# Reordering of the Vector engine's work across the attention scan's preparation phase and its first pair

A Trainium2 kernel in raw Bass, reviewed for correctness before it was run.

## The reference

~~~python
import numpy as np
import jax
import jax.numpy as jnp
def _softmax(x, axis=-1):
    return jax.nn.softmax(x, axis=axis)
def _gelu(x):
    return jax.nn.gelu(x, approximate=True)
def _silu(x):
    return jax.nn.silu(x)
def _sigmoid(x):
    return jax.nn.sigmoid(x)
def _layernorm(x, axis=-1, eps=1e-05):
    m = jnp.mean(x, axis=axis, keepdims=True)
    v = jnp.var(x, axis=axis, keepdims=True)
    return (x - m) / jnp.sqrt(v + eps)
def _scatter_add(tgt, idx, src, axis=0):
    return tgt.at[idx].add(src)
def _segment_sum(src, seg, n):
    return jax.ops.segment_sum(src, seg, n)
kernel_name = 'mk_macaron_d1_jaxref_r8_a5039a'
def setup_inputs(seed: int=0):
    np.random.seed(seed)
    _w = jnp.asarray
    def _L0_attn_setup():
        import jax, jax.numpy as jnp
        import numpy as np
        EPS = 1e-06
        def rmsnorm(x, w):
            return x * jax.lax.rsqrt(jnp.mean(x * x, axis=-1, keepdims=True) + EPS) * w
        def rope(x, freqs):
            xr = x.reshape(x.shape[:-1] + (-1, 2))
            c, s = (jnp.cos(freqs), jnp.sin(freqs))
            x0, x1 = (xr[..., 0], xr[..., 1])
            return jnp.stack([x0 * c - x1 * s, x0 * s + x1 * c], axis=-1).reshape(x.shape)
        B_, L, D = (2, 256, 256)
        Din, H, P, N = (512, 64, 64, 128)
        key = jax.random.key(seed)
        ks = jax.random.split(key, 10)
        sd = lambda fan: 1.0 / np.sqrt(fan)
        f32 = jnp.float32
        return {'x': jax.random.normal(ks[0], (B_, L, D), f32), 'Wx': (jax.random.normal(ks[1], (Din, D)) * sd(D)).astype(f32), 'Wz': (jax.random.normal(ks[2], (Din, D)) * sd(D)).astype(f32), 'WB': (jax.random.normal(ks[3], (H * N, D)) * sd(D)).astype(f32), 'WC': (jax.random.normal(ks[4], (H * N, D)) * sd(D)).astype(f32), 'Wdt': jax.random.uniform(ks[5], (H, D), f32, -0.0001, 0.0001), 'Wlam': (jax.random.normal(ks[6], (H, D)) * sd(D)).astype(f32), 'Wth': (jax.random.normal(ks[7], (H * (N // 2), D)) * sd(D)).astype(f32), 'A_log': jnp.log(jnp.linspace(1.0, N, H)).astype(f32), 'Bn_w': jnp.ones((N,), f32), 'Cn_w': jnp.ones((N,), f32), 'B_bias': jnp.ones((H, N), f32), 'C_bias': jnp.ones((H, N), f32), 'Wout': (jax.random.normal(ks[8], (D, Din)) * sd(Din)).astype(f32)}
    _L0_attn_in = _L0_attn_setup()
    def _L0_ffn_setup():
        import jax, jax.numpy as jnp
        import numpy as np
        TOP_K = 8
        key = jax.random.key(seed)
        ks = jax.random.split(key, 5)
        B, S, H, I, E = (1, 256, 256, 96, 64)
        scale = 0.02
        return {'hidden_states': jax.random.normal(ks[0], (B, S, H), jnp.float32), 'Wr': jax.random.normal(ks[1], (E, H), jnp.float32) * scale, 'Wg': jax.random.normal(ks[2], (E, H, I), jnp.float32) * scale, 'Wu': jax.random.normal(ks[3], (E, H, I), jnp.float32) * scale, 'Wd': jax.random.normal(ks[4], (E, I, H), jnp.float32) * scale}
    _L0_ffn_in = _L0_ffn_setup()
    _d = {'L0_attn_x': _L0_attn_in['x'], 'L0_attn_Wx': _L0_attn_in['Wx'], 'L0_attn_Wz': _L0_attn_in['Wz'], 'L0_attn_WB': _L0_attn_in['WB'], 'L0_attn_WC': _L0_attn_in['WC'], 'L0_attn_Wdt': _L0_attn_in['Wdt'], 'L0_attn_Wlam': _L0_attn_in['Wlam'], 'L0_attn_Wth': _L0_attn_in['Wth'], 'L0_attn_A_log': _L0_attn_in['A_log'], 'L0_attn_Bn_w': _L0_attn_in['Bn_w'], 'L0_attn_Cn_w': _L0_attn_in['Cn_w'], 'L0_attn_B_bias': _L0_attn_in['B_bias'], 'L0_attn_C_bias': _L0_attn_in['C_bias'], 'L0_attn_Wout': _L0_attn_in['Wout'], 'L0_ffn_Wr': _L0_ffn_in['Wr'], 'L0_ffn_Wg': _L0_ffn_in['Wg'], 'L0_ffn_Wu': _L0_ffn_in['Wu'], 'L0_ffn_Wd': _L0_ffn_in['Wd']}
    _x0 = _d['L0_attn_x']
    _d['L0_attn_x'] = jax.random.normal(jax.random.fold_in(jax.random.key(seed), 1), (4, 512, 256), dtype=_x0.dtype)
    del _x0
    return _d
def reference(L0_attn_x, L0_attn_Wx, L0_attn_Wz, L0_attn_WB, L0_attn_WC, L0_attn_Wdt, L0_attn_Wlam, L0_attn_Wth, L0_attn_A_log, L0_attn_Bn_w, L0_attn_Cn_w, L0_attn_B_bias, L0_attn_C_bias, L0_attn_Wout, L0_ffn_Wr, L0_ffn_Wg, L0_ffn_Wu, L0_ffn_Wd):
    def _L0_attn_ref(x, Wx, Wz, WB, WC, Wdt, Wlam, Wth, A_log, Bn_w, Cn_w, B_bias, C_bias, Wout):
        import jax, jax.numpy as jnp
        import numpy as np
        EPS = 1e-06
        def rmsnorm(x, w):
            return x * jax.lax.rsqrt(jnp.mean(x * x, axis=-1, keepdims=True) + EPS) * w
        def rope(x, freqs):
            xr = x.reshape(x.shape[:-1] + (-1, 2))
            c, s = (jnp.cos(freqs), jnp.sin(freqs))
            x0, x1 = (xr[..., 0], xr[..., 1])
            return jnp.stack([x0 * c - x1 * s, x0 * s + x1 * c], axis=-1).reshape(x.shape)
        B_, L, D = x.shape
        H = A_log.shape[0]
        N = B_bias.shape[1]
        Din = Wx.shape[0]
        P = Din // H
        xp = x @ Wx.T
        z = x @ Wz.T
        Bm = (x @ WB.T).reshape(B_, L, H, N)
        Cm = (x @ WC.T).reshape(B_, L, H, N)
        Bm = rmsnorm(Bm, Bn_w) + B_bias
        Cm = rmsnorm(Cm, Cn_w) + C_bias
        dt = jax.nn.softplus(x @ Wdt.T)
        lam = jax.nn.sigmoid(x @ Wlam.T)
        theta = (x @ Wth.T).reshape(B_, L, H, N // 2)
        theta_cumsum = jnp.cumsum(theta * dt[..., None], axis=1)
        Bm = rope(Bm, theta_cumsum)
        Cm = rope(Cm, theta_cumsum)
        xh = xp.reshape(B_, L, H, P)
        A = -jnp.exp(A_log)
        alpha = jnp.exp(dt * A)
        beta = (1.0 - lam) * dt * alpha
        gamma = lam * dt
        def step(carry, inputs):
            h, B_prev, x_prev = carry
            Bt, Ct, xt, at, bt, gt = inputs
            h = at[..., None, None] * h + jnp.einsum('bh,bhn,bhp->bhnp', bt, B_prev, x_prev) + jnp.einsum('bh,bhn,bhp->bhnp', gt, Bt, xt)
            yt = jnp.einsum('bhn,bhnp->bhp', Ct, h)
            return ((h, Bt, xt), yt)
        h0 = jnp.zeros((B_, H, N, P), x.dtype)
        carry0 = (h0, jnp.zeros((B_, H, N), x.dtype), jnp.zeros((B_, H, P), x.dtype))
        seq = (Bm.transpose(1, 0, 2, 3), Cm.transpose(1, 0, 2, 3), xh.transpose(1, 0, 2, 3), alpha.transpose(1, 0, 2), beta.transpose(1, 0, 2), gamma.transpose(1, 0, 2))
        _, ys = jax.lax.scan(step, carry0, seq)
        y = ys.transpose(1, 0, 2, 3).reshape(B_, L, H * P)
        y = y * jax.nn.silu(z)
        return y @ Wout.T
    def _L0_ffn_ref(hidden_states, Wr, Wg, Wu, Wd):
        import jax, jax.numpy as jnp
        import numpy as np
        TOP_K = 8
        B, S, H = hidden_states.shape
        E = Wr.shape[0]
        T = B * S
        x = hidden_states.reshape(T, H)
        logits = jnp.einsum('th,eh->te', x, Wr)
        probs = jax.nn.softmax(logits.astype(jnp.float32), axis=-1)
        w, idx = jax.lax.top_k(probs, TOP_K)
        w = w / jnp.sum(w, axis=-1, keepdims=True)
        w = w.astype(x.dtype)
        combine = jnp.zeros((T, E), x.dtype).at[jnp.arange(T)[:, None], idx].add(w)
        gate = jnp.einsum('th,ehi->eti', x, Wg)
        up = jnp.einsum('th,ehi->eti', x, Wu)
        h = jax.nn.silu(gate) * up
        out = jnp.einsum('eti,eih,te->th', h, Wd, combine)
        return out.reshape(B, S, H)
    x = L0_attn_x
    x = x + 0.5 * _L0_ffn_ref(_layernorm(x, axis=-1), L0_ffn_Wr, L0_ffn_Wg, L0_ffn_Wu, L0_ffn_Wd)
    x = x + _L0_attn_ref(_layernorm(x, axis=-1), L0_attn_Wx, L0_attn_Wz, L0_attn_WB, L0_attn_WC, L0_attn_Wdt, L0_attn_Wlam, L0_attn_Wth, L0_attn_A_log, L0_attn_Bn_w, L0_attn_Cn_w, L0_attn_B_bias, L0_attn_C_bias, L0_attn_Wout)
    x = x + 0.5 * _L0_ffn_ref(_layernorm(x, axis=-1), L0_ffn_Wr, L0_ffn_Wg, L0_ffn_Wu, L0_ffn_Wd)
    return x
_drawn_inputs = setup_inputs
def setup_inputs(seed=0):
    import zlib
    import numpy as np
    out = dict(_drawn_inputs(seed))
    spreads = {'L0_attn_Bn_w': (1.0, 0.6),
     'L0_attn_Cn_w': (1.0, 0.6),
     'L0_attn_B_bias': (1.0, 0.2),
     'L0_attn_C_bias': (1.0, 0.2)}
    factors = {'L0_attn_Wdt': 64.0,
     'L0_attn_Wth': 3.48,
     'L0_ffn_Wr': 8.0,
     'L0_ffn_Wg': 8.0,
     'L0_ffn_Wu': 8.0,
     'L0_ffn_Wd': 8.0}
    for name, (base, spread) in spreads.items():
        noise = np.random.default_rng([zlib.crc32(name.encode()), seed]).standard_normal(out[name].shape)
        drawn = base * np.exp(spread * noise) if base else spread * noise
        out[name] = jnp.asarray(drawn.astype(out[name].dtype))
    for name, factor in factors.items():
        out[name] = (out[name] * factor).astype(out[name].dtype)
    return out
~~~

## The kernel before

This version passed the check below.

Parts that the change does not touch are left out, as marked.

~~~python
from contextlib import ExitStack, nullcontext
import numpy as np
import concourse.bass as bass
from concourse import mybir
F32 = mybir.dt.float32
F32R = mybir.dt.float32r
I32, U32 = mybir.dt.int32, mybir.dt.uint32
ALU = mybir.AluOpType
ACT = mybir.ActivationFunctionType
AX_X = mybir.AxisListType.X
P = 128
BATCH, SEQ, D = 4, 512, 256
SG = 2
KD = D // P
NE, NI, TOPK = 64, 96, 8
TT = SEQ // P
RT = SG * TT
NH2 = BATCH // SG
NRB = 2 * NE
LB = NRB + NE
HEAD = NE // 2
RING = 5
NXG, NWD, NYS = 3, 4, 3
NI2 = 2 * NI
SLOTS = LB * P
NH, HP, NS = 64, 8, 128
NP = NH // 2
CL = 64
NC = SEQ // CL
DIN = NH * HP
KI = DIN // P
UN = 4
PW = 2 * HP
ENDW = 2 * HP * NC
ROWW = 2 * SEQ + ENDW
BCW, THW = 4 * KD * P, KD * P
ATW = BCW + THW
EPS_LN, EPS_NORM = 1e-5, 1e-6
MAGIC = 12582912.0
TWO_PI = 6.283185
class Signal:
    def __init__(self, every, ctx, nc, name, ahead=0, unit=1):
        self.sem, self.first, self.unit = ctx.enter_context(nc.semaphore(name)), 1 + ahead, unit
# ... lines 44 to 54 left out
def build(nc, x_in, w_gu, w_down, w_router, w_att, w_x, w_z, w_dtl, w_dth, a_log, w_out, bias_in, norm_w_in,
          rank_in, ident_in, cst_in, out):
    with ExitStack() as ctx:
# ... lines 58 to 64 left out
        def sb_in(c):
            return lambda name, shape, dt=F32: c.enter_context(nc.sbuf_tensor(name, shape, dt))
        psum = lambda name, shape: ctx.enter_context(nc.psum_tensor(name, shape, F32))
# ... lines 68 to 80 left out
        CST = {}
# ... lines 82 to 131 left out
        xd, yd = (nc.dram_tensor(n, [SLOTS, D], F32, kind="Internal").ap() for n in ("xd", "yd"))
        watt_dram = nc.dram_tensor("watt_dram", [NP, P, 2, ATW], F32R, kind="Internal").ap().bitcast(F32)
# ... lines 134 to 164 left out
        HALF = SEQ // 2
        stdr = sb("stdr", [100, HALF])[:, :]
        NORM_ROWS = [slice(28, 36), slice(92, 100)]
# ... lines 168 to 188 left out
        row_dram = nc.dram_tensor("row_dram", [NP, 2, ROWW], F32, kind="Internal").ap()
        rr_dram = [nc.dram_tensor(f"rr_dram{i}", [8, SEQ], F32, kind="Internal").ap() for i in range(2)]
# ... lines 191 to 219 left out
        LN_TILES = [(xc, sq, xn, xh, xl, std, rstd, bank[2], bank[3]),
# ... lines 221 to 270 left out
        CHAIN = 50
# ... lines 272 to 430 left out
        GI = {0: 0, 2: 1, 3: 2}
# ... lines 432 to 489 left out
        def blocks_pe(e, c):
            B = c * LB
# ... lines 492 to 545 left out
        def blocks_act(e, c):
            B = c * LB
# ... lines 548 to 571 left out
        def blocks_dve(e, c):
            B = c * LB
# ... lines 574 to 600 left out
        LATE = 10
        by_four = lambda a, m: a[4 * P * m:4 * P * (m + 1), :].rearrange("(p b) d -> p (b d)", b=4)
        def blocks_sp(e, c):
            B = c * LB
# ... lines 605 to 756 left out
        e_wbh, e_wbs, e_thh, e_ths = (ev(n) for n in "e_wbh e_wbs e_thh e_ths".split())
        is_first = lambda b: isinstance(b, int) and b == 0
        pair_of = lambda a, q: a[q] if isinstance(q, int) else a[bass.ds(q, 1)].rearrange(
            "a p w -> (a p) w" if len(a.shape) == 3 else "a p h w -> (a p) h w")
# ... lines 761 to 769 left out
        W = [bank[4], bank[5], bank[6], bank[7]]
        XBANK = [bank[0], bank[1]]
        SSB, YB = bank[2], bank[3]
# ... lines 773 to 777 left out
        def prep_pe(e, b, r):
            def inner(t):
                for k in range(KD):
                    ins = e.matmul(xbanks[t][:, :], xn[:, k, t * P:(t + 1) * P], wx_sb[:, k, :], start=k == 0, stop=k == KD - 1)
                ins.then_inc(e_p2.sem, 1)
            e.wait_ge(a_aw.sem, a_aw.at(6 * (b + 1)))
            for k in range(KD):
                ins = e.matmul(W[0][0:NH, :], wdth_sb[:, k, :], xn[:, k, 0:SEQ], start=k == 0, stop=k == KD - 1)
            for s in range(2):
                for t in range(TT):
                    for k in range(KD):
                        ins = e.matmul(W[1 + s][:, t * P:(t + 1) * P], xn[:, k, t * P + s:(t + 1) * P + s], wdtl_sb[:, k, :],
                                       start=k == 0, stop=k == KD - 1)
            ins.then_inc(e_p1.sem, 1)
            e.wait_ge(e_xl.sem, e_xl.at(KD * (b + 1)))
            first = None if is_first(b) else (b - 1) * (NP // 2) + 1
            A_pe(e, b * NP, 0, first, [0, 1, 2])
            unread(e, bank[2][:, :], 16)
            A_pe(e, b * NP, 0, first, [3])
            A_pe(e, b * NP + 1, 1, first, [0, 1])
            ss_pe(e, b * NP, 0)
            A_pe(e, b * NP + 1, 1, first, [2, 3])
            inner(0)
            e.wait_ge(e_p4.sem, e_p4.at(b + 1))
            e.nop(nofuse=True)
            for k in range(NC):
                ins = e.matmul(W[2][CL:P, k * CL:(k + 1) * CL], dect[:, k * CL:(k + 1) * CL], ident[0:NH, 0:NH],
                               start=True, stop=True)
            ins.then_inc(e_p5.sem, 1)
            ss_pe(e, b * NP + 1, 1)
            inner(1)
            e.wait_ge(e_pd.sem, e_pd.at(b * PREP_STEPS + 3))
            e.wait_ge(e_p3.sem, e_p3.at(2 * b + 2))
            T_pe(e, b * NP, 0, first)
            inner(2)
            inner(3)
            A_pe(e, b * NP + 2, 2, None if is_first(b) else (b - 1) * (NP // 2) + 2)
        def prep_act(e, b):
            for i in range(2 if is_first(b) else 0):
                wb_high_act(e, i, i, None)
                th_high_act(e, i, i, None)
            e.wait_ge(e_p1.sem, e_p1.at(b + 1))
            parts = ((sp_e[0:NH, 0, :], W[0][0:NH, :]), (tok(sp_e, 1), steps_of(0)), (tok(sp_e, 2), steps_of(1)))
            for s in range(2):
                ins = e.activation(lamk[:, s], tail_of(s), ACT.Sigmoid)
            ins.then_inc(e_p3.sem, 1)
            for o, i in parts:
                ins = e.activation(o, i, ACT.Abs)
            ins.then_inc(e_pc.sem, 1)
            A_act(e, b * NP, 0, [0])
            e.wait_ge(e_pc.sem, e_pc.at(6 * b + 1))
            e.activation(hm(sp_e), hm(sp_e), ACT.Exp, scale=-1.0)
            e.activation(tm(sp_e), tm(sp_e), ACT.Exp, scale=-1.0).then_inc(e_pc.sem, 1)
            e.activation(neg_a[:, :], neg_a[:, :], ACT.Exp).then_inc(e_pc.sem, 1)
            A_act(e, b * NP, 0, [1])
            e.wait_ge(e_pc.sem, e_pc.at(6 * b + 3))
            e.activation(neg_a[:, :], neg_a[:, :], ACT.Copy, scale=-1.0).then_inc(e_pc.sem, 1)
            e.wait_ge(e_pu.sem, e_pu.at(b + 1))
            e.activation(hm(sp_l), hm(sp_u), ACT.Ln)
            e.activation(tm(sp_l), tm(sp_u), ACT.Ln).then_inc(e_pc.sem, 1)
            A_act(e, b * NP, 0, [2, 3])
            e.wait_ge(e_pc.sem, e_pc.at(6 * b + 5))
            e.wait_ge(e_p6.sem, e_p6.at(b + 1))
            e.activation(alpha, dth, ACT.Exp, scale=neg_a[:, 0:1]).then_inc(e_pc.sem, 1)
            A_act(e, b * NP + 1, 1, [0, 1])
            A_act(e, b * NP + 1, 1, [2, 3])
            R_act(e, b * (NP // 2))
            e.wait_ge(e_p5.sem, e_p5.at(b + 1))
            src = W[2][CL:P, :].rearrange("p (k a q) -> p k q a", k=NC, a=2)
            e.activation(decay_t[CL:P, :, :, :], src, ACT.Copy).then_inc(e_p3.sem, 1)
            if is_first(b):
                wb_high_act(e, 2, 0, 1)
        PREP_STEPS = 12
        e_pd, e_pu, e_p6 = ev("e_pd"), ev("e_pu"), ev("e_p6")
        sp_e, sp_u, sp_l = rot[1][:, 0:2, :], rot[1][:, 2:4, :], btr
        hm, tm = (lambda a: a[0:NH, 0, :]), (lambda a: a[:, 1, :])
        tok = lambda a, s: a[:, 1, (s - 1) * TT * NH:s * TT * NH].rearrange("p (t n) -> p t n", t=TT)
        steps_of = lambda s: W[1 + s][:, :].rearrange("p (t n) -> p t n", t=TT)[:, :, 0:NH]
        tail_of = lambda s: W[1 + s][:, :].rearrange("p (t n) -> p t n", t=TT)[:, :, NH:]
        def prep_dve(e, b):
            n = [0]
            def step(ins):
                ins.then_inc(e_pd.sem, 1)
                n[0] += 1
                e.wait_ge(e_pd.sem, e_pd.at(b * PREP_STEPS + n[0]))
            starts = lambda a: a.rearrange("p (k c) -> p k c", k=NC)[:, :, 0:1]
            e.memset(one[:, :], 1.0)
            for i in range(2 if is_first(b) else 0):
                wb_low_dve(e, i, i)
                th_low_dve(e, i, i)
            e.wait_ge(e_pc.sem, e_pc.at(6 * b + 2))
            for part in (hm, tm):
                ins = e.tensor_scalar(part(sp_u), part(sp_e), 1.0, None, ALU.add)
            ins.then_inc(e_pu.sem, 1)
            e.wait_ge(e_pu.sem, e_pu.at(b + 1))
            for part in (hm, tm):
                ins = e.scalar_tensor_tensor(part(sp_e), part(sp_u), 1.0, part(sp_e), ALU.subtract, ALU.subtract)
            step(ins)
            e.wait_ge(e_pc.sem, e_pc.at(6 * b + 5))
            for part in (hm, tm):
                ins = e.tensor_tensor(part(sp_l), part(sp_l), part(sp_e), ALU.subtract)
            step(ins)
            e.scalar_tensor_tensor(dth, W[0][0:NH, :], 0.0, sp_l[0:NH, 0, :], ALU.max, ALU.add).then_inc(e_p6.sem, 1)
            for s in range(2):
                ins = e.scalar_tensor_tensor(dtk[:, s], steps_of(s), 0.0, tok(sp_l, s + 1), ALU.max, ALU.add)
            step(ins)
            e.wait_ge(e_pc.sem, e_pc.at(6 * b + 6))
            step(e.tensor_copy(alpha0, alpha))
            step(e.memset(starts(alpha0), 0.0))
            step(e.tensor_tensor(alpha, alpha, alpha0, ALU.subtract))
            step(e.tensor_tensor_scan(dect, alpha0, alpha, 0.0, ALU.mult, ALU.add))
            e.tensor_copy(hrow[:, 0:SEQ], dth)
            e.tensor_copy(hrow[:, SEQ:2 * SEQ], alpha0)
            end_rows = hrow[:, 2 * SEQ:ROWW].rearrange("p (c k) -> p c k", k=NC)
            e.memset(end_rows[:, :, 0:2], 0.0)
            ends = dect.rearrange("p (k c) -> p k c", k=NC)[:, 1:NC - 1, CL - 1]
            e.tensor_copy(end_rows[:, :, 2:NC], ends.unsqueeze(1).to_broadcast([NH, 2 * HP, NC - 2])).then_inc(e_p4.sem, 1)
            e.tensor_tensor(gam, lamk[:, 0], dtk[:, 0], ALU.mult)
            step(e.tensor_scalar(oml, lamk[:, 1], -1.0, 1.0, ALU.mult, ALU.add))
            step(e.tensor_tensor(dlt, oml, dtk[:, 1], ALU.mult))
            step(e.tensor_tensor(coef, gam, dlt, ALU.add))
            step(e.tensor_scalar(cinv[:, :, :], coef, 1e-30, None, ALU.max))
            step(e.reciprocal(cinv[:, :, :], cinv[:, :, :]))
            e.tensor_tensor(rho[:, :, :].rearrange("p n t -> p t n"), cinv[:, :, :], gam, ALU.mult)
            assert n[0] == PREP_STEPS
            wide = lambda a, t: a[:, t, :].unsqueeze(2).to_broadcast([P, NH, HP])
            for t in range(TT):
                if t == 2 and is_first(b):
                    wb_low_dve(e, 2, 0)
                if t == 2:
                    R_dve(e, b * (NP // 2))
                e.wait_ge(e_p2.sem, e_p2.at(TT * b + t + 1))
                src = xbanks[t][:, :].rearrange("p (n d) -> p n d", n=NH)
                ins = e.tensor_tensor(x1[:, :, t, :], src, wide(coef, t), ALU.mult)
            ins.then_inc(e_x12.sem, 1)
            e.wait_ge(e_x12.sem, e_x12.at(b + 1))
            e.memset(st[:, :], 0.0)
            e.memset(YB[CL:P, 0:2 * PW], 0.0).then_inc(e_z0.sem, 1)
        e_x12, e_z0 = ev("e_x12"), ev("e_z0")
        def wb_load_sp(e, b, q, j):
            if is_first(b):
                e.wait_ge(e_wbs.sem, e_wbs.at(q))
                e.nop(nofuse=True)
                e.dma_start(wb_raw[:, :], pair_of(w_att, q)[:, 0:BCW]).then_inc(a_wbr.sem, 16)
            else:
                e.dma_start(wb[j % 2][:, :, :].bitcast(F32), pair_of(watt_dram, q)[:, :, 0:BCW]).then_inc(a_wb[j % 2].sem, 16)
        def th_load_sp(e, b, q, j):
            if is_first(b):
                e.wait_ge(e_ths.sem, e_ths.at(q))
                e.nop(nofuse=True)
                e.dma_start(th_raw[:, :], pair_of(w_att, q)[:, BCW:]).then_inc(a_thr.sem, 16)
            else:
                e.dma_start(th[j % 2][:, :, :].bitcast(F32), pair_of(watt_dram, q)[:, :, BCW:]).then_inc(a_th[j % 2].sem, 16)
        def wb_store_sp(e, q, j):
            e.wait_ge(e_wbs.sem, e_wbs.at(q + 1))
            e.nop(nofuse=True)
            e.dma_start(pair_of(watt_dram, q)[:, :, 0:BCW], wb[j % 2][:, :, :].bitcast(F32)).then_inc(a_wst[j % 2].sem, 16)
        def th_store_sp(e, q, j):
            e.wait_ge(e_ths.sem, e_ths.at(q + 1))
            e.nop(nofuse=True)
            e.dma_start(pair_of(watt_dram, q)[:, :, BCW:], th[j % 2][:, :, :].bitcast(F32)).then_inc(a_tst[j % 2].sem, 16)
        def wb_high_act(e, q, j, stored):
            e.wait_ge(a_wbr.sem, a_wbr.at(q + 1))
            e.nop(nofuse=True)
            if stored is not None:
                e.wait_ge(e_pj.sem, e_pj.at(4 * (q - 1)))
                e.nop(nofuse=True)
                e.wait_ge(a_wst[j % 2].sem, a_wst[j % 2].at(stored))
                e.nop(nofuse=True)
            e.activation(wb[j % 2][:, 0, :], wb_raw[:, :], ACT.Copy).then_inc(e_wbh.sem, 1)
        def wb_low_dve(e, q, j):
            e.wait_ge(e_wbh.sem, e_wbh.at(q + 1))
            e.tensor_tensor(wb[j % 2][:, 1, :], wb_raw[:, :], wb[j % 2][:, 0, :].bitcast(F32), ALU.subtract).then_inc(e_wbs.sem, 1)
        def th_high_act(e, q, j, stored):
            e.wait_ge(a_thr.sem, a_thr.at(q + 1))
            e.nop(nofuse=True)
            if stored is not None:
                e.wait_ge(e_th.sem, e_th.at(q - 1))
                e.nop(nofuse=True)
                e.wait_ge(a_tst[j % 2].sem, a_tst[j % 2].at(stored))
                e.nop(nofuse=True)
            e.activation(th[j % 2][:, 0, :], th_raw[:, :], ACT.Copy).then_inc(e_thh.sem, 1)
        def th_low_dve(e, q, j):
            e.wait_ge(e_thh.sem, e_thh.at(q + 1))
            e.tensor_tensor(th[j % 2][:, 1, :], th_raw[:, :], th[j % 2][:, 0, :].bitcast(F32), ALU.subtract).then_inc(e_ths.sem, 1)
        def attn_load_sp(e, b):
            wb_load_sp(e, b, 0, 0)
            th_load_sp(e, b, 0, 0)
            for dst, src in ((wx_sb, w_x), (wdtl_sb, w_dtl), (wdth_sb, w_dth),
                             (bias, bias_in), (norm_w, norm_w_in), (neg_a, a_log)):
                e.dma_start(dst[:], src).then_inc(a_aw.sem, 16)
            if is_first(b):
                wb_store_sp(e, 0, 0)
                th_store_sp(e, 0, 0)
            wb_load_sp(e, b, 1, 1)
            th_load_sp(e, b, 1, 1)
        def early_sp(e, b):
            if is_first(b):
                wb_store_sp(e, 1, 1)
                wb_load_sp(e, b, 2, 0)
                th_store_sp(e, 1, 1)
                wb_store_sp(e, 2, 0)
                wb_load_sp(e, b, 3, 1)
            else:
                for i in range(2):
                    e.wait_ge(e_pj.sem, e_pj.at(4 * (b * NP + 1 + i)))
                    e.nop(nofuse=True)
                    wb_load_sp(e, b, 2 + i, i)
        def prep_sp(e, b):
            e.wait_ge(e_p4.sem, e_p4.at(b + 1))
            e.nop(nofuse=True)
            for a in range(2):
                r = slice(a * NP, (a + 1) * NP)
                e.dma_start(row_dram[:, a, 0:SEQ], hrow[r, 0:SEQ]).then_inc(a_roww.sem, 16)
                e.dma_start(row_dram[:, a, 2 * SEQ:ROWW], hrow[r, 2 * SEQ:ROWW]).then_inc(a_roww.sem, 16)
                for kp in range(2):
                    dst = row_dram[:, kp, SEQ + a * (SEQ // 2):SEQ + (a + 1) * (SEQ // 2)]
                    s4 = hrow[r, SEQ:2 * SEQ].rearrange("p (t k c) -> p t k c", t=TT, k=2)
                    e.dma_start(dst.rearrange("q (t c) -> q t c", t=TT), s4[:, :, kp, :]).then_inc(a_roww.sem, 16)
            R_sp1(e, b * (NP // 2))
            e.wait_ge(a_roww.sem, a_roww.at(8 * (b + 1)))
            e.nop(nofuse=True)
            dt_sp(e, 0, 0)
            al_sp(e, 0, 0)
            R_sp2(e, b * (NP // 2), 0)
            dt_sp(e, 1, 1)
            R_sp3(e, b * (NP // 2), 0)
            end_sp(e, 0, 0)
            al_sp(e, 1, 1)
            end_sp(e, 1, 1)
        def row_sp(e, dst, q, cols, sem):
            for a in range(2):
                src = row_dram[q] if isinstance(q, int) else row_dram[bass.ds(q, 1)].rearrange("a r w -> (a r) w")
                half = slice(CL * a, CL * a + CL)
                e.dma_start(dst[half, :], src[a:a + 1, cols].to_broadcast([CL, cols.stop - cols.start])).then_inc(sem, 16)
        def dt_sp(e, q, j):
            row_sp(e, dt_bc[j % 2], q, slice(0, SEQ), a_dt[j % 2].sem)
        def al_sp(e, q, j):
            row_sp(e, al_bc[j % 2], q, slice(SEQ, 2 * SEQ), a_al[j % 2].sem)
        def end_sp(e, q, j):
            row_sp(e, end_bc[j % 4], q, slice(2 * SEQ, ROWW), a_end[j % 4].sem)
        def T_pe(e, m, j, cnt):
            if cnt is None:
                e.wait_ge(e_ths.sem, e_ths.at(m + 1))
            else:
                e.wait_ge(a_th[j % 2].sem, a_th[j % 2].at(cnt))
            e.wait_ge(e_nfr.sem, e_nfr.at(m))
            split_matmul(e, W[2][:, :], [(pair_w(th[j % 2], 0, k), xpair[k]) for k in range(KD)], True, True).then_inc(e_th.sem, 1)
        def T_dve1(e, m, j, cnt):
            e.wait_ge(e_th.sem, e_th.at(m + 1))
            e.wait_ge(a_dt[j % 2].sem, a_dt[j % 2].at(2 * cnt))
            e.scalar_tensor_tensor(W[2][:, :], W[2][:, :], float(1 / (2 * np.pi)), dt_bc[j % 2][:, :], ALU.mult, ALU.mult).then_inc(e_tu.sem, 1)
            e.wait_ge(e_tu.sem, e_tu.at(m + 1))
            e.wait_ge(e_nfr.sem, e_nfr.at(m))
            e.tensor_tensor_scan(cum[:, :], ones, W[2][:, :], 0.0, ALU.mult, ALU.add).then_inc(e_cum.sem, 1)
        def T_dve2(e, m, j):
            e.wait_ge(e_rnd.sem, e_rnd.at(m + 1))
# ... lines 1035 to 1134 left out
        def F_dve3(e, n, j, q, types):
# ... lines 1136 to 1140 left out
            X, R = xbc[j], rot[j % 2]
# ... lines 1142 to 1147 left out
        def F_pool(e, n, j, types):
            R = rot[j % 2]
# ... lines 1150 to 1176 left out
        def G_pe(e, p, j):
            R = rot[j % 2]
# ... lines 1179 to 1211 left out
        def K2_pe(e, p, j):
# ... lines 1213 to 1216 left out
            S = st_in.rearrange("p (o d k) -> p o k d", o=2, d=HP)
# ... lines 1218 to 1264 left out
        def in_turn(j, first, last):
            T = not (last and j == UN - 1)
            A = not last or j == 0
            SS = not last or j <= 1
            RG = j % 2 == 1 and not (last and j == 3)
            K = not (first and j == 0)
            return T, A, SS, RG, K
        def turn_pe(e, b, it, first, last):
            N, Q, NB = b * NP + it * UN, it * UN, NP // UN
            for j in range(UN):
                n, q, p, jp = N + j, Q + j, N + j - 1, (j - 1) % UN
                T, A, SS, RG, K = in_turn(j, first, last)
                ac = None if is_first(b) else (b - 1) * (NP // 2) + it * 2 + (j + 3) // 2 + 1
                tc = None if is_first(b) else (b - 1) * (NP // 2) + it * 2 + (j + 2) // 2 + 1
                Y = not (first and j < 2)
                if SS:
# ... lines 1281 to 1305 left out
        def turn_act(e, b, it, first, last):
            N, Q, NB = b * NP + it * UN, it * UN, NP // UN
            for j in range(UN):
                n, q, p, jp = N + j, Q + j, N + j - 1, (j - 1) % UN
                T, A, SS, RG, K = in_turn(j, first, last)
# ... lines 1311 to 1331 left out
                if RG:
                    e.activation(std[:, 0:1], half_pi[:, 0:1], ACT.Sin)
                if is_first(b) and not last:
                    wb_high_act(e, q + 4, j, it * 2 + j // 2 + 2)
                if is_first(b) and not (last and j >= 1):
                    th_high_act(e, q + 3, j + 1, it * 2 + (j + 1) // 2 + 1)
                if A:
                    A_act(e, n + 3, j + 3, [2, 3], behind_transposes)
        def turn_pool(e, b, it, first, last):
            N, Q, NB = b * NP + it * UN, it * UN, NP // UN
            for j in range(UN):
                n, q, p, jp = N + j, Q + j, N + j - 1, (j - 1) % UN
                T, A, SS, RG, K = in_turn(j, first, last)
# ... lines 1345 to 1348 left out
                    scatter_turn_pool(e, b, n, q, it, j)
                D_pool(e, n, j)
                if T:
                    e.wait_ge(e_xcc.sem, e_xcc.at(n + 1))
                    e.nop(nofuse=True)
                    own_pool(e, n + 1, q + 1)
                F_pool(e, n, j, [0])
                F_pool(e, n, j, [1])
        def turn_dve(e, b, it, first, last):
            N, Q, NB = b * NP + it * UN, it * UN, NP // UN
            for j in range(UN):
                n, q, p, jp = N + j, Q + j, N + j - 1, (j - 1) % UN
                T, A, SS, RG, K = in_turn(j, first, last)
                gm = b * (NP // 2) + it * 2 + j // 2
                if T:
                    T_dve1(e, n + 1, j + 1, b * (NP // 2) + it * 2 + (j + 1) // 2 + 1)
                F_dve2(e, n, j, b * (NP // 2) + it * 2 + j // 2 + 1)
                if T:
                    T_dve2(e, n + 1, j + 1)
                if K:
                    K_dve1(e, p, jp)
                if j % 2 == 1 and not (first and j == 1):
                    Y_dve(e, n - 2, q - 3, b * (NP // 2) + it * 2 + (j - 3) // 2, n + 1 + T)
                F_dve1(e, n, j, b * NB + it + 1)
                if RG:
                    R_dve(e, gm + 1)
                F_dve3(e, n, j, q, [0])
                F_dve3(e, n, j, q, [1])
                if gathers(b):
                    gather_turn_dve(e, b, n, q, it, j)
                if is_first(b) and not last:
                    wb_low_dve(e, q + 4, j)
                if is_first(b) and not (last and j >= 1):
                    th_low_dve(e, q + 3, j + 1)
                if K:
                    K_dve2(e, p, jp, b * NB + it + (j > 0))
        def turn_sp(e, b, it, first, last):
            N, Q, NB = b * NP + it * UN, it * UN, NP // UN
            for j in range(UN):
                n, q, p, jp = N + j, Q + j, N + j - 1, (j - 1) % UN
                T, A, SS, RG, K = in_turn(j, first, last)
                gm = b * (NP // 2) + it * 2 + j // 2
                if is_first(b) and not (last and j >= 1):
                    wb_store_sp(e, q + 3, j + 1)
                if is_first(b) and not last:
                    wb_load_sp(e, b, q + 4, j)
                if is_first(b) and not (last and j >= 2):
                    th_store_sp(e, q + 2, j)
                if not (last and j >= 2):
                    e.wait_ge(e_tu.sem, e_tu.at(n + 1))
                    e.nop(nofuse=True)
                    dt_sp(e, q + 2, j + 2)
                    e.wait_ge(e_H.sem, e_H.at(n - 1))
                    e.nop(nofuse=True)
                    end_sp(e, q + 2, j + 2)
                if not (last and j >= 1):
                    e.wait_ge(e_th.sem, e_th.at(n + 2))
                    e.nop(nofuse=True)
                    th_load_sp(e, b, q + 3, j + 1)
                if not last:
                    e.wait_ge(e_pj.sem, e_pj.at(4 * (n + 3)))
                    e.nop(nofuse=True)
                    if not is_first(b):
                        wb_load_sp(e, b, q + 4, j)
                if RG:
                    R_sp1(e, gm + 1)
                if not (last and j >= 2):
                    e.wait_ge(e_D.sem, e_D.at(n + 1))
                    e.nop(nofuse=True)
                    al_sp(e, q + 2, j + 2)
                if RG:
                    R_sp2(e, gm + 1, (j // 2 + 1) % 2)
                    R_sp3(e, gm + 1, (j // 2 + 1) % 2)
        def pairs_pe(e, b):
            N, NB, G = b * NP, NP // UN, b * (NP // 2)
            e.wait_ge(e_x12.sem, e_x12.at(b + 1))
            e.wait_ge(e_z0.sem, e_z0.at(b + 1))
            T_pe(e, N + 1, 1, None if is_first(b) else (b - 1) * (NP // 2) + 1)
            turn_pe(e, b, 0, True, False)
            with e.Fori(1, NB - 1) as it:
                turn_pe(e, b, it, False, False)
            turn_pe(e, b, NB - 1, False, True)
            p, j = N + NP - 1, UN - 1
            Y_pe(e, p - 1, j - 1, (b + 1) * (NP // 2) - 1)
            G_pe(e, p, j)
            tr_pe(e, p, j, 0, 0)
            z_pe(e, b, 2)
            tr_pe(e, p, j, 1, 0)
            unread(e, SSB[:, :], 2)
            K2_pe(e, p, j)
            z_pe(e, b, 3)
            Y_pe(e, p, j, 0)
        def pairs_act(e, b):
            N, NB, G = b * NP, NP // UN, b * (NP // 2)
            T_act2(e, N, 0)
            A_act(e, N + 2, 2, [0, 1])
            T_act3(e, N, 0)
            if is_first(b):
                th_high_act(e, 2, 0, 1)
                wb_high_act(e, 3, 1, 1)
            A_act(e, N + 2, 2, [2, 3])
            e.wait_ge(e_x12.sem, e_x12.at(b + 1))
            XP_act(e, N, 0, 0)
            turn_act(e, b, 0, True, False)
            with e.Fori(1, NB - 1) as it:
                turn_act(e, b, it, False, False)
            turn_act(e, b, NB - 1, False, True)
            p, j = N + NP - 1, UN - 1
            K_act(e, p, j, 0, 0)
            z_act(e, b, 2)
            K_act(e, p, j, 1, 0)
            z_act(e, b, 3)
        def pairs_pool(e, b):
            N, NB, G = b * NP, NP // UN, b * (NP // 2)
            if gathers(b):
                e.memset(acc4, 0.0).then_inc(e_az.sem, 1)
            e.wait_ge(e_x12.sem, e_x12.at(b + 1))
            e.nop(nofuse=True)
            own_pool(e, N, 0)
            turn_pool(e, b, 0, True, False)
            with e.Fori(1, NB - 1) as it:
                turn_pool(e, b, it, False, False)
            turn_pool(e, b, NB - 1, False, True)
        def pairs_dve(e, b):
            N, NB, G = b * NP, NP // UN, b * (NP // 2)
            T_dve1(e, N, 0, G + 1)
            T_dve2(e, N, 0)
            if is_first(b):
                th_low_dve(e, 2, 0)
            if is_first(b):
                wb_low_dve(e, 3, 1)
            turn_dve(e, b, 0, True, False)
            with e.Fori(1, NB - 1) as it:
                turn_dve(e, b, it, False, False)
            turn_dve(e, b, NB - 1, False, True)
            p, j = N + NP - 1, UN - 1
            K_dve1(e, p, j)
            K_dve2(e, p, j, (b + 1) * NB)
            Y_dve(e, p, NP - 2, (b + 1) * (NP // 2) - 1, N + NP)
        def pairs_sp(e, b):
            N, NB, G = b * NP, NP // UN, b * (NP // 2)
            e.wait_ge(e_th.sem, e_th.at(N + 1))
            e.nop(nofuse=True)
            th_load_sp(e, b, 2, 0)
            turn_sp(e, b, 0, True, False)
            with e.Fori(1, NB - 1) as it:
                turn_sp(e, b, it, False, False)
            turn_sp(e, b, NB - 1, False, True)
            e.wait_ge(e_t.sem, e_t.at(2 * (N + NP - 3)))
            e.nop(nofuse=True)
            e.dma_start(wz_sb, w_z).then_inc(a_tw.sem, 16)
            e.dma_start(wo_sb, w_out).then_inc(a_tw.sem, 16)
            if is_first(b):
                for i in range(2):
                    e.wait_ge(a_wst[i].sem, a_wst[i].at(NP // 2))
                    e.wait_ge(a_tst[i].sem, a_tst[i].at(NP // 2))
        def z_pe(e, b, f):
            e.wait_ge(a_tw.sem, a_tw.at(2 * (b + 1)))
            if f == 0:
                e.wait_ge(e_X.sem, e_X.at(4 * (b + 1) * NP))
            else:
                e.wait_ge(e_sz.sem, e_sz.at(KI * b + f))
            for k in range(KD):
                ins = e.matmul(XBANK[1][:, :], wz_sb[:, k, f * P:(f + 1) * P], xn[:, k, 0:SEQ], start=k == 0, stop=k == KD - 1)
            ins.then_inc(e_z.sem, 1)
        def z_act(e, b, f):
            e.wait_ge(e_ssm.sem, e_ssm.at((b + 1) * NP))
            e.wait_ge(e_z.sem, e_z.at(KI * b + f + 1))
            e.activation(silu_z[f], XBANK[1][:, :], ACT.Silu).then_inc(e_sz.sem, 1)
        def tail_pe(e, b):
            e.wait_ge(e_sz.sem, e_sz.at(KI * (b + 1)))
            unread(e, SSB[:, :], 6)
            e.wait_ge(e_yev.sem, e_yev.at((b + 1) * (NP // 2)))
            for f in range(KI):
                for t in range(TT):
                    ins = e.transpose(bank[f][:, t * P:(t + 1) * P], ysb[:, t, f * P:(f + 1) * P], ident[:, :])
                ins.then_inc(e_yT.sem, 1)
            if gathers(b):
                tokens_pe(e, b)
            unread(e, bank[5][:, :], 5)
            e.wait_ge(e_gt.sem, e_gt.at(KI * (b + 1)))
            for m in range(KD):
                for f in range(KI):
                    ins = e.matmul(bank[4 + m][:, :], wo_sb[:, f, m * P:(m + 1) * P], gated[:, f, :], start=f == 0, stop=f == KI - 1)
                ins.then_inc(e_o.sem, 1)
        def tail_dve(e, b, s):
            e.wait_ge(e_Y.sem, e_Y.at((b + 1) * NP))
            for f in range(KI):
                e.wait_ge(e_sz.sem, e_sz.at(KI * b + f + 1))
                e.wait_ge(e_yT.sem, e_yT.at(KI * b + f + 1))
                e.tensor_tensor(gated[:, f, :], silu_z[f], bank[f][:, :], ALU.mult).then_inc(e_gt.sem, 1)
            if gathers(b):
                tokens_dve(e, b)
            for m in range(KD):
                e.wait_ge(e_o.sem, e_o.at(KD * b + m + 1))
                e.tensor_tensor(stream(s)(m), stream(s)(m), bank[4 + m][:, :], ALU.add)
        NCONST = 4
        LNF = NH2 * SG
        ln_run = lambda scan: LNF if scan < SG else LNF + SG
        seq_of = lambda a, n: a[n:n + 1, :, :, :].rearrange("a p k t -> (a p) k t")
        block = ctx.enter_context(nc.Block())
        def start_signals(e, n):
            for v in signals[n::5]:
                if v.first:
                    e.sem_inc(v.sem, v.first)
        @block.tensor
        def _(e):
            start_signals(e, 0)
            pe_regs.extend(e.alloc_register(f"pe_owner{i}") for i in range(4))
            e.wait_ge(a_const.sem, a_const.at(NCONST))
            e.wait_ge(e_init.sem, e_init.at(3))
            e.wait_ge(a_x.sem, a_x.at(BATCH))
            ffn_pe(e, 0, 0)
            end_phase(e, 0)
            for scan in range(SG + 1):
                if scan == SG:
                    route_pe(e, NH2, 0, LNF + SG)
                    end_phase(e, SG + 1)
                with (nullcontext(scan) if scan < SG else e.Fori(SG, BATCH)) as b:
                    layernorm_pe(e, b + ln_run(scan), [stream(b)], True)
                    unread(e, bank[6][:, :], 3)
                    e.wait_ge(e_xn.sem, e_xn.at(KD * (b + ln_run(scan) + 1)))
                    prep_pe(e, b, b + ln_run(scan))
                    pairs_pe(e, b)
                    tail_pe(e, b)
                    end_phase(e, b + 1 + scan // SG, 18)
            ffn_pe(e, 1, LNF + BATCH)
            end_phase(e, BATCH + 2)
        @block.scalar
        def _(e):
            start_signals(e, 1)
            e.wait_ge(a_const.sem, a_const.at(NCONST))
            e.activation(before[:, :], rank_raw[:, 0:P], ACT.Copy)
            e.activation(every[:, :], rank_raw[:, P:2 * P], ACT.Copy)
            e.activation(col[:, :], rank_raw[:, 2 * P:], ACT.Copy).then_inc(e_init.sem, 1)
            e.wait_ge(e_init.sem, e_init.at(3))
            ffn_act(e, 0, 0)
            end_phase(e, 0)
            for scan in range(SG + 1):
                if scan == SG:
                    route_act(e, NH2, 0, LNF + SG)
                    end_phase(e, SG + 1)
                with (nullcontext(scan) if scan < SG else e.Fori(SG, BATCH)) as b:
                    layernorm_act(e, b + ln_run(scan), [stream(b)], b)
                    prep_act(e, b)
                    pairs_act(e, b)
                    end_phase(e, b + 1 + scan // SG)
            ffn_act(e, 1, LNF + BATCH)
            end_phase(e, BATCH + 2)
        @block.gpsimd
        def _(e):
            start_signals(e, 2)
            e.memset(mean_w[:, :], 1.0 / D)
            e.memset(xn[:, :, SEQ:], 0.0)
# ... lines 1603 to 1668 left out
def arrays_of(a):
# ... lines 1670 to 1680 left out
    nw = np.concatenate([np.tile(a[w].reshape(NS // 2, 2), (2, 1)) for w in ("L0_attn_Bn_w", "L0_attn_Cn_w")], axis=1)
# ... lines 1682 to 1686 left out
    head = p[:, None] // CL == np.tile(np.arange(2), 2)[None]
# ... lines 1688 to 1710 left out
def kernel(**inputs):
# ... lines 1712 to 1715 left out
    args = [nc.dram_tensor(n, v.shape, mybir.dt.from_np(v.dtype), kind="ExternalInput").ap() for n, v in arrays.items()]
    out = nc.dram_tensor("out_x", (BATCH, P, KD, SEQ), F32, kind="ExternalOutput").ap()
# ... lines 1718 to 1722 left out
~~~

## The change

The change starts the rotary-angle chain of a scan's first pair sooner. The scaling by dt and the cumulative sum now run in `prep_dve`, between the second and third x tiles, as soon as the theta matmul is available. ScalarE can then begin rounding for pair 0 while VectorE finishes the x tiles. To clear the way, the low-part split of the third pair's B/C weights moves from the preparation phase into `pairs_dve`, after `T_dve2`.

~~~diff
--- before.py
+++ after.py
@@ -901,12 +901,11 @@
             e.tensor_tensor(rho[:, :, :].rearrange("p n t -> p t n"), cinv[:, :, :], gam, ALU.mult)
             assert n[0] == PREP_STEPS
             wide = lambda a, t: a[:, t, :].unsqueeze(2).to_broadcast([P, NH, HP])
             for t in range(TT):
-                if t == 2 and is_first(b):
-                    wb_low_dve(e, 2, 0)
                 if t == 2:
                     R_dve(e, b * (NP // 2))
+                    T_dve1(e, b * NP, 0, b * (NP // 2) + 1)
                 e.wait_ge(e_p2.sem, e_p2.at(TT * b + t + 1))
                 src = xbanks[t][:, :].rearrange("p (n d) -> p n d", n=NH)
                 ins = e.tensor_tensor(x1[:, :, t, :], src, wide(coef, t), ALU.mult)
             ins.then_inc(e_x12.sem, 1)
@@ -1470,11 +1469,11 @@
                 turn_pool(e, b, it, False, False)
             turn_pool(e, b, NB - 1, False, True)
         def pairs_dve(e, b):
             N, NB, G = b * NP, NP // UN, b * (NP // 2)
-            T_dve1(e, N, 0, G + 1)
             T_dve2(e, N, 0)
             if is_first(b):
+                wb_low_dve(e, 2, 0)
                 th_low_dve(e, 2, 0)
             if is_first(b):
                 wb_low_dve(e, 3, 1)
             turn_dve(e, b, 0, True, False)
~~~

## The check

The check is the build for the chip, then a run in the instruction-level simulator with its race detector on. The run must end, and the outputs must be finite and agree with the reference within bounds. The ways it can end:

A. it passes
B. a data race: two accesses to the same memory (SBUF, PSUM or DRAM) that nothing orders, a PSUM bank conflict among them
C. a semaphore race: a wait that different increments can meet, or an increment or clear that is not ordered with a wait and can change what the wait sees
D. deadlock or hang: instructions wait on each other for ever, whether the build finds the cycle, the simulator stops, or the run times out
E. NaN or inf turns up in an output or on the way
F. wrong values: finite, but they differ from the reference by more than the check allows
G. a read of memory that was never written or still holds another tile's data, or an access out of bounds
H. the build refuses the kernel: no space, an operand or instruction that the hardware rules do not allow, or a check of the builder such as low-precision accumulation
I. the chip stops the program with an error

## The review, before the run

**PE against the moved T_dve1.** `T_dve1` waits for `e_th` at m+1. `prep_pe` issues `T_pe(e, b * NP, 0, first)` after `inner(1)` and before `inner(2)`. VectorE has already finished its twelve prep steps and the `e_p4` increment by the time it reaches `T_dve1`. `T_pe` also needs `e_p3.at(2 * b + 2)`, which ScalarE gives after `R_act` and the decay copy, before its `wb_high_act(e, 2, 0, 1)`. There is no cycle between PE, ACT and DVE here.

**W[2].** `T_pe` overwrites the transposed decay only after `e_p3` shows that ACT has read it. `inner(2)` and `inner(3)` already followed `T_pe` on PE with theta live in W[2], so their banks cannot be W[2]. The in-place scaling and the scan are ordered by `e_th` and `e_tu`. Safe.

**cum.** It is guarded by `e.wait_ge(e_nfr.sem, e_nfr.at(m))`, unchanged. Nothing visible between the old and new position touches it.

**Counts.** `e_tu`, `e_cum`, `e_wbs` and `e_ths` receive the same number of increments as before. wb splits still run in the order 0, 1, 2, 3, and th splits in the order 0, 1, 2. The arguments agree: `b * (NP // 2) + 1` equals the old `G + 1`.

**Scans with b > 0.** `early_sp` waits only on `e_pj`, which does not depend on the moved instructions. `prep_sp` then reaches `dt_sp(e, 0, 0)`, which needs `e_p4` and the row stores, plus whatever `R_sp1` waits for. `R_dve` still precedes `T_dve1`, so a later `R_sp2` can be fed. Fine.

**Scan 0, the SP queue.** This place deserves the least trust. `T_dve1` waits for `a_dt[j % 2].at(2 * cnt)`, with j=0 and cnt=1. That means both DMAs of `dt_sp(e, 0, 0)`, which SP issues inside `prep_sp`.

Before `prep_sp`, SP should run `early_sp`. Its first-scan branch contains `wb_store_sp(e, 2, 0)`, which waits for `e_wbs.at(3)`. `wb_load_sp(e, b, 3, 1)` waits for the same value because `wb_raw` is a single buffer.

The third `e_wbs` increment comes only from `wb_low_dve(e, 2, 0)`. The first two come from the `range(2)` loop at the start of `prep_dve`.

- Old order on VectorE: tiles 0 and 1, `wb_low_dve(2)`, `R_dve`, tiles 2 and 3, `T_dve1`. The split needs only `e_wbh` at 3. ACT gives that from SP's earlier `wb_load_sp(e, b, 2, 0)`, the first pair's projections and the store of slot 0. SP gets its third `e_wbs` and moves on to `prep_sp`.
- New order: tiles 0 and 1, `R_dve`, `T_dve1`, tiles 2 and 3, `T_dve2`, `wb_low_dve(2)`. VectorE waits at `T_dve1` for `a_dt[0]`. SP waits in `early_sp` for `e_wbs` at 3, which sits behind that `T_dve1`.

The result is a closed loop: SP `wb_store_sp(2)` → DVE `wb_low_dve(2)` → DVE `T_dve1` → SP `dt_sp(0)` → SP `wb_store_sp(2)`. `R_dve` may block even sooner if it needs `R_sp1`, which is also in `prep_sp`. Each queue is in order, so nothing can step around it.

**Is early_sp really ahead of prep_sp?** The SP block is not shown. With the opposite order, the old kernel's `wb_low_dve(2)` would wait for weights loaded after all of `prep_sp`. `R_dve` stood behind that split, and `R_sp2`/`R_sp3` in `prep_sp` very likely publish `R_dve`'s result. The old kernel would then have hung, yet it passed. The later-scan branch of `early_sp` waits only for the projections of pairs 0 and 1, which fits a place ahead of `prep_sp` but does not prove it.

**Numerics, shapes, dtypes.** No operand changes. `dt_bc`, `ones` and the weight buffers are used as before.

Chances: A 7%, B 2%, C 1%, D 87%, E 0.5%, F 1%, G 1%, H 0.3%, I 0.2%.

Forecast: D

## The result

The version deadlocked.

~~~text
DeadlockException: Deadlock detected!
simulate(): machine quiescent with 5 timeline(s) still parked — deadlock:
  core 0 I-17577: parked on SemWait { wait: SyncWait { sync_type: semaphore, id: 206, ant_name: Some("e_cum"), wait_mode: sem_ge_imm, wait_value: Some(2), wait_reg: None }, receive_overhead_ns: 4 }
  core 0 I-22282: parked on SemWait { wait: SyncWait { sync_type: semaphore, id: 245, ant_name: Some("e_x12"), wait_mode: sem_ge_imm, wait_value: Some(2), wait_reg: None }, receive_overhead_ns: 8 }
  core 0 I-26055: parked on SemWait { wait: SyncWait { sync_type: semaphore, id: 175, ant_name: Some("a_r1"), wait_mode: sem_ge_imm, wait_value: Some(33), wait_reg: None }, receive_overhead_ns: 11 }
  core 0 I-32445: parked on SemWait { wait: SyncWait { sync_type: semaphore, id: 201, ant_name: Some("e_wbs"), wait_mode: sem_ge_imm, wait_value: Some(4), wait_reg: None }, receive_overhead_ns: 0 }
  core 0 I-5024: parked on SemWait { wait: SyncWait { sync_type: semaphore, id: 201, ant_name: Some("e_wbs"), wait_mode: sem_ge_imm, wait_value: Some(4), wait_reg: None }, receive_overhead_ns: 12 }
  Core 0: SP waits for DVE, DVE waits for SP.
  The program has branches, so an instruction said to be still to come may never run.
  Core 0: SP is stuck at I-32445 (EventSemaphore, just before kernel.py:933): e_wbs (Sem201) is 3 and must be >= 4. DVE I-26075 (TensorTensor, kernel.py:949) would add 1, but comes 12 instructions after I-26055, where DVE is stuck; 9 more instructions would add to it.
  Core 0: DVE is stuck at I-26055 (EventSemaphore, just before kernel.py:1091): a_r1 (Sem175) is 1 and must be >= 33. SP I-32464 (DMACopy, kernel.py:1099) would add 16, but comes 15 instructions after I-32445, where SP is stuck; 35 more instructions would add to it.
  Core 0: PL is stuck at I-22282 (EventSemaphore, just before kernel.py:1161): e_x12 (Sem245) is 1 and must be >= 2. DVE I-26066 (TensorTensor, kernel.py:910) would add 1, but comes 7 instructions after I-26055, where DVE is stuck; 2 more instructions would add to it.
  Core 0: ACT is stuck at I-17577 (EventSemaphore, just before kernel.py:1040): e_cum (Sem206) is 1 and must be >= 2. DVE I-26062 (TensorScalarPtr, kernel.py:1031) would add 1, but comes 5 instructions after I-26055, where DVE is stuck; 35 more instructions would add to it.
  Core 0: PE is stuck at I-5024 (EventSemaphore, just before kernel.py:51): e_wbs (Sem201) is 3 and must be >= 4. DVE I-26075 (TensorTensor, kernel.py:949) would add 1, but comes 12 instructions after I-26055, where DVE is stuck; 9 more instructions would add to it.
~~~

## The repair

A later version passed the same check. Against the failing version:

~~~diff
--- before.py
+++ after.py
@@ -896,18 +896,20 @@
             step(e.tensor_scalar(oml, lamk[:, 1], -1.0, 1.0, ALU.mult, ALU.add))
             step(e.tensor_tensor(dlt, oml, dtk[:, 1], ALU.mult))
             step(e.tensor_tensor(coef, gam, dlt, ALU.add))
             step(e.tensor_scalar(cinv[:, :, :], coef, 1e-30, None, ALU.max))
             step(e.reciprocal(cinv[:, :, :], cinv[:, :, :]))
             e.tensor_tensor(rho[:, :, :].rearrange("p n t -> p t n"), cinv[:, :, :], gam, ALU.mult)
             assert n[0] == PREP_STEPS
             wide = lambda a, t: a[:, t, :].unsqueeze(2).to_broadcast([P, NH, HP])
             for t in range(TT):
+                if t == 2 and is_first(b):
+                    wb_low_dve(e, 2, 0)
                 if t == 2:
                     R_dve(e, b * (NP // 2))
                     T_dve1(e, b * NP, 0, b * (NP // 2) + 1)
                 e.wait_ge(e_p2.sem, e_p2.at(TT * b + t + 1))
                 src = xbanks[t][:, :].rearrange("p (n d) -> p n d", n=NH)
                 ins = e.tensor_tensor(x1[:, :, t, :], src, wide(coef, t), ALU.mult)
             ins.then_inc(e_x12.sem, 1)
             e.wait_ge(e_x12.sem, e_x12.at(b + 1))
             e.memset(st[:, :], 0.0)
@@ -1466,19 +1468,18 @@
             own_pool(e, N, 0)
             turn_pool(e, b, 0, True, False)
             with e.Fori(1, NB - 1) as it:
                 turn_pool(e, b, it, False, False)
             turn_pool(e, b, NB - 1, False, True)
         def pairs_dve(e, b):
             N, NB, G = b * NP, NP // UN, b * (NP // 2)
             T_dve2(e, N, 0)
             if is_first(b):
-                wb_low_dve(e, 2, 0)
                 th_low_dve(e, 2, 0)
             if is_first(b):
                 wb_low_dve(e, 3, 1)
             turn_dve(e, b, 0, True, False)
             with e.Fori(1, NB - 1) as it:
                 turn_dve(e, b, it, False, False)
             turn_dve(e, b, NB - 1, False, True)
             p, j = N + NP - 1, UN - 1
             K_dve1(e, p, j)
~~~

## Which parts matter

Each of these was run through the same check:

- only the part of the repair at lines 905 to 905 (from `if t == 2:`) of the failing version: failed with a data race ("RaceCondition: Single-core race (core 0) / WRITE(wb0) without proper synchronization with prior op READ(wb0) which is PE instruction #1472, but this WRITE is only synchronized with PE instructions through #1470. / Prior Instruction I-5026 :  PE Matmult out=[dt.float32@bank0_set:[[512, 128], [1, 512]]] in=[dt.float32r@xh_set:[[1024, 128], [1, 512]], dt.float32r@wb0_set+1024:[[2048, 128], [1, 128]]] start_tensor_calc=False stop_tensor_calc=False tile_size=(128, 128) tile_position=(0, 0) ")
- only the part of the repair at lines 1475 to 1475 (from `wb_low_dve(e, 2, 0)`) of the failing version: deadlocked, as before

## Why

The fault is where `wb_low_dve(e, 2, 0)` now stands. It was moved out of `prep_dve`, where it stood in front of `R_dve`, into `pairs_dve`, behind `T_dve2`. In the first scan it gives the third increment of `e_wbs`. SP needs that increment before it can issue what `R_dve` waits for.

**SP in code order.** `early_sp` reaches `wb_store_sp(e, 2, 0)`, whose first line is `e.wait_ge(e_wbs.sem, e_wbs.at(q + 1))`, that is `e_wbs.at(3)`. The tool gives the raw values: "e_wbs (Sem201) is 3 and must be >= 4". The signal starts at 1 (`self.first` is `1 + ahead`), so 3 means two splits done, and 4 is the third. Those two come from the `range(2)` loop at the start of `prep_dve`. The wait stands just before kernel.py:933, which counts out to the `dma_start` of `wb_store_sp`. `prep_sp`, with its `R_sp1`, comes later in SP's queue. The tool confirms this: the first DMA still to add to `a_r1` "comes 15 instructions after I-32445, where SP is stuck".

**DVE in code order.** After x tiles 0 and 1 it enters the `t == 2` step: `R_dve`, then `T_dve1`, then the last two tiles. Only after those, in `pairs_dve`, come `T_dve2` and `wb_low_dve(e, 2, 0)`. DVE is parked at I-26055 with `a_r1` at 1 and needing 33, two DMA completions short. The split at kernel.py:949 "comes 12 instructions after I-26055".

So SP waits for a split queued behind DVE's wait, and DVE waits for DMAs queued behind SP's wait. Each queue is in order, so the cycle closes: "SP waits for DVE, DVE waits for SP."

I-26055 must lie in `R_dve`, whose body is left out. The `T_dve1` scan that feeds `e_cum` is still 5 instructions ahead, and the last x tile, which feeds `e_x12`, is 7 ahead. DVE therefore never reached the moved `T_dve1`. The other three engines are followers. PL needs `e_x12` from the tile loop, ACT needs `e_cum` from `T_dve1`, and PE needs the same third `e_wbs`.

**The repair** is one move with two halves. It puts `wb_low_dve(e, 2, 0)` back in front of `R_dve` under `is_first(b)`, and deletes the copy in `pairs_dve`.

- The insertion is what breaks the loop. The split, whose only wait of its own is for the ACT high part, then no longer lies behind DVE's wait. SP can pass `early_sp` and issue `R_sp1`.
- Insertion alone ends in a data race instead. The split is then written twice, and the race is a write of `wb0` against a PE Matmult reading `wb0_set+1024`, the low half (BCW = 1024). By the code the inserted split's increment had already released that reader, and the write is the second split; the message as printed does not name the writer.
- Deletion alone "deadlocked, as before", since no third split then stands in front of `R_dve`.

Both halves are needed, and together they cure the fault by restoring the order of split before `R_dve`. They silence nothing.

The early `T_dve1` stays in the repaired version, which passes, so that half of the change is not the cause. By the code, a split placed between `R_dve` and `T_dve1` would still deadlock at `R_dve` (not run). A split placed behind `T_dve1` would also block at that function's `a_dt` wait, because `dt_sp(e, 0, 0)` is in `prep_sp` too (not run on its own).

The evidence does not print the bodies of `R_dve` and `R_sp1`. Their link through `a_r1` is read from position and from the tool's line numbers.

## On a chip

The same hang would be expected on a chip: SP and VectorE each run their own in-order stream and would wait on each other's semaphore until the execute times out. This rests on the code and on the Trainium skill's page "Debugging Trainium Hangs", which lists an unsatisfiable set of semaphore waits as a cause of kernel hangs; it was not run on a chip.

## The review in hindsight

The forecast and the cause were right. The deciding step was to ask who gives the third `e_wbs` and what SP must pass before `prep_sp`: "The third `e_wbs` increment comes only from `wb_low_dve(e, 2, 0)`." With the SP block not shown, the review settled the order of `early_sp` and `prep_sp` by arguing that the opposite order would have hung the old kernel. The tool's instruction distances confirm that order.

One detail was off. The main loop was drawn through `T_dve1` and its `a_dt[0]` wait, with `R_dve` left as "may block even sooner if it needs `R_sp1`". The run parked in the `R_dve` step, before `T_dve1`, and the repair keeps `T_dve1` early. By the code, moving the split behind `R_dve` was enough by itself (not run alone). The body of `R_dve` was left out, so the hedge was fair.

## What to carry to other kernels

When an instruction moves later in one engine's queue, list every wait it now stands behind, and for each find the engine that satisfies it. Then check whether that engine must first pass a wait which the moved instruction satisfies. Unchanged increment totals, as here, do not show that two in-order queues can still advance. When a move is undone, undo both ends: leaving both copies of the write traded this deadlock for a data race.
